# A change to a kernel

A Trainium2 kernel in raw Bass. Each change is traced through the code before it is run; then its result is given, and at the end why.

## The inputs

The reference program's inputs, by name, type and shape:

~~~text
x: float32 [10000, 512]
src: int32 [10000]
dst: int32 [10000]
L0_gnn_W1: float32 [512, 512]
L0_gnn_b1: float32 [512]
L0_gnn_W2: float32 [512, 512]
L0_gnn_b2: float32 [512]
L1_gnn_eps: float32 []
L1_gnn_W1: float32 [512, 512]
L1_gnn_b1: float32 [512]
L1_gnn_W2: float32 [512, 512]
L1_gnn_b2: float32 [512]
L1_gnn_gamma: float32 [512]
L1_gnn_beta: float32 [512]
L2_gnn_W_self: float32 [512, 512]
L2_gnn_b_self: float32 [512]
L2_gnn_W_neigh: float32 [512, 512]
L2_gnn_b_neigh: float32 [512]
L2_gnn_ln_gamma: float32 [512]
L2_gnn_ln_beta: float32 [512]
L3_gnn_W: float32 [512, 1024]
L3_gnn_b: float32 [512]
~~~

## The kernel

This version passes the check below. Parts that the changes do not touch are left out, as marked.

~~~python
from contextlib import ExitStack, contextmanager
import concourse.bass as bass
from concourse import mybir
P = 128
D = 512
C = D // P
EXT = 520
SCALE, BIAS = D, D + 1
SEL = P + 4
SAME, CONT, OPEN, LASTKEY = P, P + 1, P + 2, P + 3
LN_EPS = 1e-5
NOWHERE = 1 << 20
NODES = 10000
F32, F32R, BF16 = mybir.dt.float32, mybir.dt.float32r, mybir.dt.bfloat16
I32, I16 = mybir.dt.int32, mybir.dt.int16
# ... lines 16 to 18 left out
class Tile:
    def __init__(self, k, j, unroll):
        self.k, self.j, self.unroll = k, j, unroll
        self.t = k * unroll + j if j else k * unroll
    def slot(self, ring):
        return (self.t if isinstance(self.t, int) else self.j) % ring
    def use(self, ring):
        if isinstance(self.t, int):
            return self.t // ring
        each = self.unroll // ring
        n = self.k * each if each > 1 else self.k
        return n + self.j // ring if self.j // ring else n
def at(i, u, off, unroll, tiles, stage):
    tile = Tile(i + (u + off) // unroll, (u + off) % unroll, unroll)
    if not isinstance(i, int) or 0 <= tile.t < tiles:
        stage(tile)
def pipeline(eng, groups, lead, drain, body, ahead=2, between=None, first=2):
# ... lines 36 to 44 left out
def wait(eng, sem, value):
    if not isinstance(value, int) or value > 0:
        eng.wait_ge(sem, value)
class Env:
# ... lines 49 to 51 left out
    def sb(self, name, shape, dt):
        return self.ctx.enter_context(self.nc.sbuf_tensor(self.prefix + name, shape, dt))
    def ring(self, name, n, shape, dt):
        return [self.sb(f"{name}{i}", shape, dt) for i in range(n)]
    def ps(self, name, shape, dt=F32):
        return self.ctx.enter_context(self.nc.psum_tensor(self.prefix + name, shape, dt))
    def sem(self, name):
        self.semaphores.append(self.nc.alloc_semaphore(self.prefix + name))
        return self.semaphores[-1]
# ... lines 61 to 67 left out
    def sems(self, name, n):
        return [self.sem(f"{name}{i}") for i in range(n)]
def uses(tiles, ring, s):
    return len(range(s, tiles, ring))
def prepare_orders(nc, io, g):
# ... lines 73 to 81 stand in the diff
    g.empty, g.free = g.listed, held.sb("free", [NT, P], F32)
    g.before_f, g.ones_f = held.sb("beforef", [P, P], F32), held.sb("onesf", [P, P], F32)
    before_f, ones_f, empty, free = g.before_f, g.ones_f, g.empty, g.free
    with ExitStack() as ctx:
        e = Env(nc, ctx, "p_")
        sb, ps, sem = e.sb, e.ps, e.sem
# ... lines 88 to 116 stand in the diff
        s_rowload = {k: sem("s_rowload" + k) for k in KEYS}
        s_iota = sem("s_iota")
        s_v = sem("s_v")
        s_one = sem("s_one")
# ... lines 121 to 124 left out
        with ExitStack() as c1:
            pcount = {k: c1.enter_context(nc.psum_tensor("p_pcount" + k, [P, 512], F32)) for k in KEYS}
            ptr = c1.enter_context(nc.psum_tensor("p_ptr", [P, 512], F32))
            pstart = c1.enter_context(nc.psum_tensor("p_pstart", [P, 512], F32))
            HOT = 8
            block = c1.enter_context(e.block())
            @block.sync
            def _(sp):
# ... lines 133 to 135 left out
                with sp.Fori(0, NT // 2) as t:
                    sp.dma_start(g.h1[bass.ds(t * P, P), :], zero_row[:, 0:D]).then_inc(q_zero, 16)
            @block.gpsimd
            def _(pool):
                pool.iota(iota_i[:, :], pattern=[[1, P]], base=0, channel_multiplier=0).then_inc(s_iota, 1)
                pool.iota(pidx_i[:, :], pattern=[[0, 1]], base=0, channel_multiplier=1).then_inc(s_iota, 1)
                pool.iota(node_i[:, :], pattern=[[P, NT]], base=0, channel_multiplier=1).then_inc(s_iota, 1)
# ... lines 143 to 150 stand in the diff
                pool.affine_select(out=g.ident[:, :], in_=g.ident[:, :], compare_op=ALU.not_equal, fill=1.0,
                                   base=0, pattern=[[-1, P]], channel_multiplier=1).then_inc(s_iota, 1)
            @block.vector
            def _(dve):
                n = [0]
                def step(ins):
                    ins.then_inc(s_v, 1)
                    n[0] += 1
                    dve.wait_ge(s_v, n[0])
# ... lines 160 to 171 left out
                for k in KEYS:
# ... lines 173 to 175 left out
                    step(dve.tensor_scalar(tmp_i[:, :], key_i[k][:, :], P - 1, None, ALU.bitwise_and))
# ... lines 177 to 202 stand in the diff
                    step(dve.tensor_reduce(total[:, :], count[k][:, :], AX.X, ALU.add))
                    step(dve.tensor_scalar(totals[:, :], ones_f[0:NT, :], total[:, 0:1], None, ALU.mult))
                    dve.wait_ge(s_pe, 2 * m + 2)
# ... lines 206 to 218 stand in the diff
                    base = 7 + 2 + 14 + 2
                    pe.wait_ge(s_v, base + m + 1 if m == 0 else base + 2 + 4)
                    pe.transpose(ptr[:, 0:NT], count[k][:, :], g.ident[0:NT, 0:NT]).then_inc(s_pe, 1)
                    pe.wait_ge(s_v, base + 2 + 4 * m + 3)
# ... lines 223 to 229 stand in the diff
            OHhiT = {k: f.ring("ohhit" + k, 2, [NT, P], F32) for k in KEYS}
# ... lines 231 to 245 stand in the diff
            ln = RootNorm(f, "ln", 2, 2)
# ... lines 247 to 258 stand in the diff
                    for row in range(NODES + 1, N + 1, third):
                        sp.dma_start(rows[row:row + third, :], zero_row[0:third, :]).then_inc(q_end, 16)
                def load(T):
                    s = T.slot(RX)
                    wait(sp, q_ext[s // 2], 16 * T.use(RX))
                    sp.dma_start(xt[:, s, 0:D], io.x[bass.ds(T.t * P, P), :]).then_inc(q_x[s], 16)
# ... lines 265 to 269 left out
                def zero(T):
                    sp.dma_start(g.h1[bass.ds((NT + T.t) // 2 * P, P), :], zero_row[:, 0:D]).then_inc(q_zero, 16)
                def body(i):
                    for u in range(0, RX, 2):
                        at(i, u, 0, RX, NT, store)
# ... lines 275 to 286 stand in the diff
                    s = T.slot(2)
                    for k in KEYS:
                        wait(dve, q_look[k], T.t - 1)
                        dve.scalar_tensor_tensor(earlier[k][s][:, :], keyrow[k][:, bass.ds(T.t * P, P)],
# ... lines 291 to 308 stand in the diff
                def aggregate_x(T):
                    ln.aggregate(dve, q_tick, T)
                def scale_x(T):
                    some = slice(T.slot(RX), T.slot(RX) + 2)
                    ln.scales(dve, T, xt[:, some, SCALE], xt[:, some, BIAS])
                def body(i):
                    for u in range(RX):
                        if u % 2:
                            at(i, u, -3, RX, NT, scale_x)
                        at(i, u, 1, RX, ET, before)
# ... lines 319 to 349 stand in the diff
                    s = T.slot(2)
                    for k in KEYS:
                        act.wait_ge(q_acc[k], T.t + 1)
                        wait(act, q_look[k], T.t - 1)
                        nc.scalar.copy(table[k][s][:, :], pbase[k][0:NT, 0:P]).then_inc(q_tab[k], 1)
                def hot(T):
                    s = T.slot(2)
                    for k in KEYS:
                        wait(act, q_hot[k], T.t)
                        act.sem_inc(q_tick, 1)
                        nc.scalar.activation(square[k][:, :], hirow[k][:, bass.ds(T.t * P, P)], ACT.Square,
                                             bias=g.minus_p[0:NT, 0:1]).then_inc(q_square[k], 1)
                    for k in KEYS:
                        act.wait_ge(q_square[k], T.t + 1)
# ... lines 364 to 386 stand in the diff
                    pe.matmul(pbase[k][0:NT, 0:P], g.ident[0:NT, 0:NT], start[k][:, :], start=True, stop=True,
                              skip_group_check=True).then_inc(q_acc[k], 1)
                def look(T):
# ... lines 390 to 411 stand in the diff
        ownerc = {"D": sb("ownercD", [P, NT], F32), "S": g.ownerc}
        selrow = {k: sb("selrow" + k, [NT, SEL], I16) for k in KEYS}
# ... lines 414 to 419 left out
        tmp_t = sb("tmpt", [NT, P], F32)
        tmp_c = sb("tmpc", [P, NT], F32)
        tmp_c2 = sb("tmpc2", [P, NT], F32)
        with ExitStack() as c4:
            f = Env(nc, c4, "o_")
            ptr = {k: f.ps("ptr" + k, [P, 512]) for k in KEYS}
            plast = {k: f.ps("plast" + k, [P, 512]) for k in KEYS}
            prank = f.ps("prank", [P, 512])
            ptips = f.ps("ptips", [P, 512])
            o_v, o_pe, o_q, o_zero, o_high = (f.sem(n) for n in ("o_v", "o_pe", "o_q", "o_zero", "o_high"))
# ... lines 430 to 436 stand in the diff
            def _(dve):
                n = [0]
                def step(ins, mark=None):
                    ins.then_inc(o_v, 1)
                    n[0] += 1
# ... lines 442 to 452 stand in the diff
                    step(dve.tensor_copy(owner[k][:, 0:1], tmp_t[:, 0:1]))
                    step(dve.tensor_tensor(owner[k][:, 1:P], rowT[k][:, 2:P + 1], rowT[k][:, 1:P], ALU.not_equal))
# ... lines 455 to 461 left out
                    step(dve.tensor_copy(tips[k][:, 2:3], back[k][:, 0:1]))
# ... lines 463 to 469 stand in the diff
                    step(dve.tensor_tensor(selrow[k][:, CONT:CONT + 1], tmp_t[:, 0:1], owner[k][:, 0:1], ALU.mult))
                    step(dve.tensor_copy(selrow[k][:, OPEN:OPEN + 1], opens[k][:, :]))
                    step(dve.tensor_copy(selrow[k][:, LASTKEY:LASTKEY + 1], final), "sel" + k)
                for m, k in enumerate(KEYS):
                    dve.wait_ge(o_pe, 4 + 2 * m)
# ... lines 475 to 477 left out
                    step(dve.tensor_tensor_scan(reach[k][:, 1, NT - 1::-1], tiprow[k][:, 3, ::-1], tiprow[k][:, 2, ::-1],
# ... lines 479 to 485 stand in the diff
                    step(dve.tensor_tensor_scan(front[k][:, :], alike[k][:, 0:P], ones_f[0:NT, :], reachc[k][:, 0:1],
# ... lines 487 to 502 left out
                step(dve.tensor_copy(g.degcol[:, :], ptr["D"][:, 2 * NT:3 * NT]))
                step(dve.tensor_scalar(tmp_c[:, :], ptr["S"][:, 2 * NT:3 * NT], 1.0, None, ALU.max))
                step(dve.reciprocal(g.rdeg[:, :], tmp_c[:, :]))
                step(dve.tensor_scalar(empty[:, :], count["S"][:, :], 0.0, None, ALU.is_equal), "empty")
                step(dve.tensor_scalar(free[:, :], owner["S"][:, :], -1.0, 1.0, ALU.mult, ALU.add))
                step(dve.tensor_tensor(free[:, P - 1:P], free[:, P - 1:P], opens["S"][:, :], ALU.subtract), "free")
# ... lines 509 to 515 left out
                step(dve.tensor_scalar(g.minus_key[:, :], g.keycol["D"][:, :], -1.0, None, ALU.mult))
# ... lines 517 to 522 stand in the diff
            @block.gpsimd
            def _(pool):
                for k in KEYS:
                    pool.memset(reach[k][:, 0, 0:1], 0.0)
# ... lines 527 to 537 stand in the diff
                    pe.wait_ge(o_v, marks["tips" + k])
                    if k == "S":
                        pe.wait_ge(o_v, marks["readD"])
                    for q in range(4):
                        ins = pe.transpose(ptips[0:1, q * NT:(q + 1) * NT], tips[k][:, q:q + 1], g.ident[0:NT, 0:NT])
                    ins.then_inc(o_pe, 1)
                pe.wait_ge(o_zero, 2)
                for k in KEYS:
                    pe.wait_ge(o_v, marks["reach" + k])
                    if k == "S":
                        pe.wait_ge(o_v, marks["lengthD"])
                    for q in range(2):
                        ins = pe.transpose(prank[0:NT, 400 + q:401 + q], reach[k][:, q, q:NT + q], g.ident[0:1, 0:1])
                    ins.then_inc(o_pe, 1)
                for k in KEYS:
                    pe.wait_ge(o_v, marks["length" + k])
# ... lines 554 to 568 stand in the diff
                    sp.dma_start(g.seldram[k], selrow[k][:, :]).then_inc(o_sel[k], 16)
                    sp.wait_ge(o_sel[k], 16)
                    sp.dma_start(g.selrows[k][:, :, :], g.seldram[k].partition_broadcast(P)).then_inc(o_bc[k], 16)
                sp.wait_ge(o_v, marks["ownerS"])
                for copy in range(2):
                    sp.dma_start(g.ownerdram[copy], owner["S"][:, :]).then_inc(o_q, 16)
# ... lines 575 to 588 left out
        slot = self.sources[n][0]
# ... lines 590 to 592 left out
        slot = self.sources[n][0]
# ... lines 594 to 614 left out
def carry_in(dve, g, k, T, psum, carry, summed, copied, carried):
    s, now, before, one = T.slot(2), T.j % len(carry), (T.j - 1) % len(carry), bass.ds(T.t, 1)
# ... lines 617 to 622 left out
def product(pe, out, hi, lo, whi, wlo, start, stop, preset=False):
    for c in range(C):
        ins = pe.matmul(out, hi[:, c, :], whi[:, c, :], start=start and c == 0, stop=False, skip_group_check=preset)
        ins = pe.matmul(out, hi[:, c, :], wlo[:, c, :], start=False, stop=False, skip_group_check=preset)
        ins = pe.matmul(out, lo[:, c, :], whi[:, c, :], start=False, stop=stop and c == C - 1,
                        skip_group_check=preset)
    return ins
def straight(groups, lead, drain, body, between=None):
    for i in range(-lead, groups + drain):
        body(i)
        if between and 0 <= i:
            between(i)
def index(g, k, T, n):
    return g.index[k][:, T.t, n:n + 1]
def fetch(pool, out, table, rows):
    return pool.indirect_dma_start(out, None, table, bass.IndirectOffsetOnAxis(ap=rows, axis=0))
def put_rows(pool, table, at_rows, rows, last_row):
    return pool.indirect_dma_start(table, bass.IndirectOffsetOnAxis(ap=at_rows, axis=0), rows, None,
                                   bounds_check=last_row, oob_is_err=False)
class Norm:
    def __init__(self, e, name, moved, group=2, last_parts=()):
        self.last_parts = last_parts
        self.moved, self.group, self.places = moved, group, 2 * group
# ... lines 646 to 656 left out
        for n, (first, size) in enumerate(self.last_parts):
# ... lines 658 to 667 left out
        some = slice(s - self.group + 1, s + 1)
# ... lines 669 to 698 left out
        self.group, self.sets = group, sets
# ... lines 700 to 749 left out
def layer0(nc, io, g, second):
    NT, N, ET = g.NT, g.N, g.tiles
    U = 4
    GR = -(-ET // U)
    QUAD, RING = 8, 16 if second else 4
    LATE = 2
# ... lines 756 to 759 left out
    with ExitStack() as ctx:
        e = Env(nc, ctx, "b_" if second else "a_")
        src, slot, bias = (g.h1, 1, io.L0_b2) if second else (g.xs[0], 0, io.L0_b1)
# ... lines 763 to 766 left out
        G = e.ring("G", U, [P, D if second else EXT], F32)
# ... lines 768 to 791 left out
            place = {k: e.sb("place" + k, [NT, P], F32) for k in "zq"}
            rank_c = {k: e.sb("rankc" + k, [P, NT], F32) for k in "zq"}
            whole, part_i, emptyc = e.sb("whole", [P, NT], I32), e.sb("parti", [P, NT], I32), e.sb("emptyc", [P, NT], F32)
# ... lines 795 to 846 left out
            def body(i):
                if second:
                    for u in range(RING):
                        if u % QUAD == LATE:
                            at(i, u, -QUAD - LATE, RING, EARLY, scales)
                        at(i, u, 4, RING, ET, start_fetch)
                        at(i, u, 2, RING, ET, residual)
                        at(i, u, -QUAD - LATE, RING, EARLY, store)
                else:
                    for u in range(U):
                        at(i, u, -2, U, ET, store)
                        at(i, u, 4, U, ET, start_fetch)
# ... lines 859 to 906 left out
            def hot_column(T):
                s = T.slot(2)
                wait(act, e_hotq, T.t)
                act.sem_inc(tick, 1)
                nc.scalar.activation(column_square[:, :], g.iota_f[:, :], ACT.Square,
                                     bias=g.minus_q[:, bass.ds(T.t, 1)]).then_inc(e_column, 1)
                act.wait_ge(e_column, T.t + 1)
                wait(act, e_pick, T.t - 1)
                nc.scalar.activation(hotq[s][:, :], column_square[:, :], ACT.Relu, bias=one_f[:, 0:1], scale=-1.0)\
                    .then_inc(e_hotq, 1)
# ... lines 917 to 1058 left out
                def step(ins):
                    ins.then_inc(e_fin, 1)
                    n[0] += 1
                    dve.wait_ge(e_fin, n[0])
# ... lines 1063 to 1069 left out
                step(dve.tensor_tensor(g.index["S"][:, 0:ET, 2], picked[:, 0:ET], found[:, 0:ET], ALU.add))
# ... lines 1071 to 1122 left out
            def body(i):
                for u in range(U):
                    at(i, u, 1, U, ET, sum_edges)
                    at(i, u, 0, U, ET, multiply)
                    at(i, u, 0, U, ET, look if second else put)
# ... lines 1128 to 1137 left out
def layer1(nc, io, g):
    NT, N = g.tiles, g.N
    U = 4
    GR = -(-NT // U)
    PAIRS = -(-NT // 2)
    LAST = ((NT - 1, 1),)
    RX = 8
    with ExitStack() as ctx:
# ... lines 1146 to 1153 left out
        G, X = e.ring("G", U, [P, EXT], F32), e.ring("X", U, [P, EXT], F32)
        H = e.ring("H", 2, [P, D], F32)
# ... lines 1156 to 1218 left out
            def body(i):
                for pair in (0, 2):
                    at(i, pair, -2, U, NT, lengths_y)
                    for u in (pair, pair + 1):
                        at(i, u, 4, U, NT, keep_x)
                    at(i, pair, -2, U, NT, scales_x)
                    for u in (pair, pair + 1):
                        at(i, u, -2, U, NT, store)
                    for u in (pair, pair + 1):
                        at(i, u, 8, U, NT, start_fetch)
# ... lines 1229 to 1264 left out
            def body(i):
                for pair in (0, 2):
                    at(i, pair // 2, 1, 2, PAIRS, relu)
                    for u in (pair, pair + 1):
                        at(i, u, 4, U, NT, high_sum)
                    for u in (pair, pair + 1):
                        at(i, u, 6, U, NT, norm_in)
                        at(i, u, 6, U, NT, weigh)
# ... lines 1273 to 1368 left out
            def body(i):
                for pair in (0, 2):
                    at(i, pair // 2, 1, 2, PAIRS, first)
                    for u in (pair, pair + 1):
                        at(i, u, 4, U, NT, sum_edges)
                    for u in (pair, pair + 1):
                        at(i, u, 0, U, NT, second)
            pipeline(pe, GR, 2, 0, body)
def layer2(nc, io, g):
    NT, N = g.tiles, g.N
    U = 8
    R = 4
    GR = -(-NT // U)
    LAST = ((NT - 1, 1),)
    with ExitStack() as ctx:
# ... lines 1384 to 1389 left out
        G, X = e.ring("G", R, [P, EXT], F32), e.ring("X", U, [P, EXT], F32)
# ... lines 1391 to 1453 left out
            def body(i):
                for pair in (0, 2, 4, 6):
                    at(i, pair, -2, U, NT, lengths_y)
                    for u in (pair, pair + 1):
                        at(i, u, 5, U, NT, start_fetch)
                    for u in (pair, pair + 1):
                        at(i, u, 2, U, NT, keep_x)
                    at(i, pair, -2, U, NT, scales_x)
                    for u in (pair, pair + 1):
                        at(i, u, -2, U, NT, store)
# ... lines 1464 to 1486 left out
            def body(i):
                for u in range(U):
                    at(i, u, 1, U, NT, high_own)
                    at(i, u, 1, U, NT, high_sum)
                    at(i, u, 3, U, NT, norm_in)
# ... lines 1492 to 1509 left out
                dve.tensor_scalar(sel[s][:, :], g.selrows["S"][:, one, 0:P], g.keycol["S"][:, one], g.rdeg[:, one],
                                  ALU.is_equal, ALU.mult).then_inc(s_sel, 1)
# ... lines 1512 to 1592 left out
            def body(i):
                for u in range(U):
                    at(i, u, 1, U, NT, sum_edges)
                    at(i, u, 0, U, NT, multiply)
            pipeline(pe, GR, 1, 0, body)
def layer3(nc, io, g):
    NT, N = g.tiles, g.N
    U = 4
    GR = -(-NT // U)
# ... lines 1602 to 1639 left out
            def body(i):
                for u in range(U):
                    at(i, u, -2, U, NT, move_tail)
# ... lines 1643 to 1660 left out
            def body(i):
                for u in range(U):
                    at(i, u, 6, U, NT, start_fetch)
                    at(i, u, 0, U, NT, fetch_x)
                    at(i, u, -3, U, NT, store)
# ... lines 1666 to 1693 left out
            def body(i):
                for u in range(U):
                    at(i, u, -1, U, NT, message)
                    at(i, u, -2, U, NT, keep_tail)
                    at(i, u, 1, U, NT, high)
                    at(i, u, 3, U, NT, norm_in)
# ... lines 1700 to 1723 left out
                dve.scalar_tensor_tensor(carry[s][:, :], carry[before][:, :], g.same["S"][0:1, one], tail0[s][:, :],
                                         ALU.mult, ALU.add).then_inc(s_carry, 1)
# ... lines 1726 to 1729 left out
                dve.scalar_tensor_tensor(psum_o[s][0:1, :], carry[before][:, :], g.cont["S"][0:1, one],
                                         psum_o[s][0:1, :], ALU.mult, ALU.add).then_inc(s_added, 1)
# ... lines 1732 to 1735 left out
            def body(i):
                for u in range(U):
                    at(i, u, -1, U, NT, add_bias)
                    at(i, u, 1, U, NT, low)
                    at(i, u, -1, U, NT, message)
                    at(i, u, -3, U, NT, carry_on)
                    at(i, u, -2, U, NT, combine)
                    at(i, u, 0, U, NT, select)
# ... lines 1744 to 1771 left out
            def body(i):
                for u in range(U):
                    at(i, u, 1, U, NT, turn)
                    at(i, u, -2, U, NT, sum_edges)
                    at(i, u, 0, U, NT, multiply)
# ... lines 1777 to 1786 left out
    NT = N // P
    g = Named()
    g.NT, g.N = NT, N
    def dram(name, shape, dt=F32):
        return nc.dram_tensor(name, shape, dt, kind="Internal").ap()
    g.h1 = dram("h1", [N, D])
    g.xs = [dram(f"x{n}", [N, EXT]) for n in range(1, 4)]
    g.sorted = {k: dram("sorted" + k, [N + P, 4]) for k in "DS"}
# ... lines 1795 to 1799 left out
        parts = e.sb("parts", [P, 8, C, D], F32R)
        g.parts = parts[:, :, :, :].rearrange("p w c n -> p (w c n)")
        g.Whi, g.Wlo = ([parts[:, 2 * slot + half] for slot in range(4)] for half in range(2))
        g.ident = e.sb("ident", [P, P], F32)
        g.hilo = e.sb("hilo", [4, 2], F32)
        g.selrows = {k: e.sb("selrows" + k, [P, NT, SEL], I16) for k in "DS"}
        g.index = {k: e.sb("index" + k, [P, NT, 3], I32) for k in "DS"}
# ... lines 1807 to 1810 left out
        g.iota_f, g.node_f = e.sb("iotaf", [P, P], F32), e.sb("nodef", [P, NT], F32)
        g.pidx, g.minus_p = e.sb("pidx", [P, 1], F32), e.sb("minusp", [P, 1], F32)
# ... lines 1813 to 1828 left out
    N = -(-nodes // (8 * P)) * 8 * P
# ... lines 1830 to 1848 left out
~~~

## The check

Each version is built for the chip and then run in the instruction-level simulator with its race detector on. The run must end, and the outputs must be finite and agree with the reference within bounds. A version can fail by a data race, a semaphore race, a deadlock, NaN or inf, wrong values, a read of memory that it has not written, or a refusal by the build. The simulator fills memory that was never written with NaN and refuses most reads of bytes that still belong to an earlier tile. The race detector takes semaphore waits and drains, with what follows from them, as order. Queue order serves between TensorE's matmuls and transposes, except in the row-tile case below; on another engine it does not order a compute instruction's write after an earlier compute instruction's read, whatever the distance. It also counts as data races, when nothing orders them, two engines on one PSUM bank and 32-partition quadrant, reads included; two matmuls from different row tiles of one tiling mode into one bank and quadrant; and two Pool instructions in which different Q7 cores both read or both write the same 16 partitions, the cores being counted from each operand's start partition. A wait on an engine's compute instruction covers its earlier compute instructions. Most reads of SBUF or PSUM bytes last written under another tensor's name are refused, padding included.

## Change 1, to the kernel above

~~~diff
--- before.py
+++ after.py
@@ -73,9 +73,9 @@
     NT, N = g.NT, g.N
     KEYS = ("D", "S")
     g.tiles = ET = -(-NODES // P)
+    EN = ET * P
     g.same, g.cont = g.keylast, g.keyprev
     g.ownerc, g.unused, g.ownerdram = g.lastc, g.minus_prev, g.lastdram
-    g.sorted = {k: nc.dram_tensor("edges" + k, [N + 3 * P, 4], F32, kind="Internal").ap() for k in KEYS}
     g.xs = [nc.dram_tensor(f"rows{n}", [N + 1, EXT], F32, kind="Internal").ap() for n in range(1, 4)]
     g.hold = ExitStack()
     held = Env(nc, g.hold, "h_")
@@ -88,29 +88,33 @@
         key_i = {k: sb("keyi" + k, [P, NT], I32) for k in KEYS}
         tmp_i = sb("tmpi", [P, NT], I32)
         key_f = {k: sb("keyf" + k, [P, NT], F32) for k in KEYS}
-        ends = sb("ends", [P, NT, 3], F32)
         hi_f = {k: sb("hif" + k, [P, NT], F32) for k in KEYS}
         lo_f = {k: sb("lof" + k, [P, NT], F32) for k in KEYS}
         hi_b, lo_b = ({k: sb(n + k, [P, NT], BF16) for k in KEYS} for n in ("hib", "lob"))
-        hirow = {k: g.parts.bitcast(I16)[0:NT, m * N:(m + 1) * N] for m, k in enumerate(KEYS)}
+        hirow = {k: g.parts.bitcast(I16)[0:NT, m * EN:(m + 1) * EN] for m, k in enumerate(KEYS)}
         iota_i = sb("iotai", [P, P], I32)
         iota_b = sb("iotab", [P, P], BF16)
         pidx_i = sb("pidxi", [P, 1], I32)
         node_i = sb("nodei", [P, NT], I32)
-        ones_b = sb("onesb", [P, 2], BF16)
+        ones_b = sb("onesb", [P, P], BF16)
         before_b = sb("beforeb", [P, P], BF16)
         count = {k: sb("count" + k, [NT, P], F32) for k in KEYS}
         start = {k: sb("start" + k, [NT, P], F32) for k in KEYS}
         colform = sb("colform", [P, NT], F32)
         total = sb("total", [NT, 1], F32)
-        totals = sb("totals", [NT, P], F32)
-        sentinel = sb("sentinel", [P, 4], F32)
+        totals, down = sb("totals", [NT, P], F32), sb("down", [NT, NT], F32)
+        psort = {k: ps("psort" + k, [P, 512]) for k in KEYS}
         c12 = ctx.enter_context(ExitStack())
         first = Env(nc, c12, "q_")
         keyrow = {k: first.sb("keyrow" + k, [P, N], I16) for k in KEYS}
         zero_row = first.sb("zerorow", [P, EXT], F32)
-        OHhi = {"D": g.parts.bitcast(BF16)[:, 2 * N:2 * N + NT * NT].rearrange("p (t h) -> p t h", h=NT),
-                "S": first.sb("ohhiS", [P, NT, NT], BF16)}
+        OHhi = {k: g.parts.bitcast(BF16)[:, 2 * EN + m * (ET * ET + 1):2 * EN + m * (ET * ET + 1) + ET * ET]
+                .rearrange("p (t h) -> p t h", h=ET) for m, k in enumerate(KEYS)}
+        SLOTS = 3
+        hot_hi = {k: first.ring("hothi" + k, SLOTS, [P, NT], F32) for k in KEYS}
+        values = {k: first.ring("values" + k, SLOTS, [P, 2 * P], F32) for k in KEYS}
+        key_up = {k: first.sb("keyup" + k, [P, NT], F32) for k in KEYS}
+        hi_square = first.sb("hisquare", [P, NT], F32)
         OHlo = {k: g.selrows[k][:, :, :].rearrange("p t c -> p (t c)").bitcast(BF16)[:, 0:N]
                 .rearrange("p (t n) -> p t n", n=P) for k in KEYS}
         s_load = sem("s_load")
@@ -143,8 +147,9 @@
                 pool.memset(g.ident[:, :], 0.0).then_inc(s_iota, 1)
                 pool.memset(ones_f[:, :], 1.0)
                 pool.memset(ones_b[:, :], 1.0)
+                for k in KEYS:
+                    pool.memset(count[k][:, :], 0.0)
                 pool.memset(zero_row[:, :], 0.0).then_inc(s_zrow, 1)
-                pool.memset(sentinel[:, :], -1.0)
                 pool.wait_ge(s_iota, 4)
                 pool.dma_start(keyrow["D"][:, :], io.dst.partition_broadcast(P)).then_inc(s_rowload["D"], 16)
                 pool.dma_start(keyrow["S"][:, :], io.src.partition_broadcast(P)).then_inc(s_rowload["S"], 16)
@@ -177,26 +182,31 @@
                     step(dve.tensor_copy(lo_f[k][:, :], tmp_i[:, :]))
                     step(dve.tensor_copy(hi_b[k][:, :], hi_f[k][:, :]))
                     step(dve.tensor_copy(lo_b[k][:, :], lo_f[k][:, :]))
-                for m, k in enumerate(("D", "S", "D")):
-                    dve.tensor_copy(ends[:, :, m], key_i[k][:, :])
-                with dve.Fori(0, NT // HOT) as group:
-                    some = bass.ds(group * HOT, HOT)
+                for k in KEYS:
+                    dve.tensor_scalar(key_up[k][:, :], key_f[k][:, :], 1.0, None, ALU.add)
+                dve.tensor_scalar(down[:, :], g.iota_f[0:NT, 0:NT], g.pidx[0:NT, 0:1], 1.0, ALU.subtract, ALU.is_equal)
+                def one_hot(some, n):
                     for k in KEYS:
-                        for out, part, width in ((OHhi[k], hi_b[k], NT), (OHlo[k], lo_b[k], P)):
-                            shape = [P, HOT, width]
+                        for out, part, width in ((OHhi[k], hi_b[k], ET), (OHlo[k], lo_b[k], P)):
+                            shape = [P, n, width]
                             ins = dve.tensor_tensor(out[:, some, :],
                                                     iota_b[:, 0:width].unsqueeze(1).broadcast_to(shape),
                                                     part[:, some].unsqueeze(2).broadcast_to(shape), ALU.is_equal)
                     ins.then_inc(s_one, 1)
+                with dve.Fori(0, ET // HOT) as group:
+                    one_hot(bass.ds(group * HOT, HOT), HOT)
+                with dve.Fori(0, 2) as part:
+                    dve.wait_ge(s_one, part + ET // HOT)
+                    one_hot(bass.ds(part * (HOT // 2 - 1) + ET // HOT * HOT, HOT // 2), HOT // 2)
                 for k in KEYS:
                     dve.wait_ge(s_rowload[k], 16)
                     step(dve.tensor_scalar(keyrow[k][:, NODES:N], keyrow[k][:, NODES:N], NODES, None, ALU.min))
                     with dve.Fori(0, 4) as quarter:
-                        part = bass.ds(quarter * (N // 4), N // 4)
+                        part = bass.ds(quarter * (EN // 4), EN // 4)
                         dve.tensor_scalar(hirow[k][:, part], keyrow[k][0:NT, part], 7, None, ALU.logical_shift_right)
                 for m, k in enumerate(KEYS):
                     dve.wait_ge(s_cnt, m + 1)
-                    step(dve.tensor_copy(count[k][:, :], pcount[k][0:NT, 0:P]))
+                    step(dve.tensor_copy(count[k][0:ET, :], pcount[k][0:ET, 0:P]))
                 for m, k in enumerate(KEYS):
                     dve.wait_ge(s_pe, 2 * m + 1)
                     step(dve.tensor_copy(colform[:, :], ptr[:, 0:NT]))
@@ -206,13 +216,13 @@
                     step(dve.tensor_copy(start[k][:, :], pstart[0:NT, 0:P]))
             @block.tensor
             def _(pe):
-                for t in range(NT):
+                for t in range(ET):
                     if t % HOT == 0:
-                        pe.wait_ge(s_one, t // HOT + 1)
+                        pe.wait_ge(s_one, t // HOT + (1 if t + HOT <= ET else 2))
                     for k in KEYS:
-                        ins = pe.matmul(pcount[k][0:NT, 0:P], OHhi[k][:, t, :], OHlo[k][:, t, :],
-                                        start=t == 0, stop=t == NT - 1)
-                        if t == NT - 1:
+                        ins = pe.matmul(pcount[k][0:ET, 0:P], OHhi[k][:, t, :], OHlo[k][:, t, :],
+                                        start=t == 0, stop=t == ET - 1)
+                        if t == ET - 1:
                             ins.then_inc(s_cnt, 1)
                 pe.wait_ge(s_iota, 5)
                 for m, k in enumerate(KEYS):
@@ -223,7 +233,7 @@
                     pe.matmul(pstart[0:NT, 0:P], colform[:, :], before_f[:, :], start=True, stop=False)
                     pe.matmul(pstart[0:NT, 0:P], before_f[0:NT, 0:NT], totals[:, :], start=False, stop=True)\
                         .then_inc(s_pe, 1)
-        U, R = 8, 8
+        U = 8
         with ExitStack() as c2:
             f = Env(nc, c2, "r_")
             square = {"D": f.sb("squareD", [NT, P], F32), "S": g.free}
@@ -231,15 +241,18 @@
             earlier = {k: f.ring("earlier" + k, 2, [P, P], BF16) for k in KEYS}
             table = {k: f.ring("table" + k, 2, [NT, P], F32) for k in KEYS}
             picked = {"D": iota_i[:, :].bitcast(F32), "S": f.sb("pickedS", [P, P], F32)}
-            posf = {k: f.ring("posf" + k, 2, [P, 1], F32) for k in KEYS}
-            posi = {k: f.ring("posi" + k, R, [P, 1], I32) for k in KEYS}
-            cargo = {k: f.ring("cargo" + k, R, [P, 4], F32) for k in KEYS}
+            EACH = 8
+            LATE = (ET - 1) // 4 * 4
+            SPLITS = [(first, EACH) for first in range(0, LATE - 4, EACH)] + [(LATE - 4, 4), (LATE, ET - LATE)]
+            place, place_i, part_i = (f.sb(n, [P, 3, 2, EACH], dt) for n, dt in
+                                      (("place", F32), ("placei", I32), ("parti", I32)))
+            hi_part, lo_part = f.sb("hipart", [P, 3, 2, EACH], F32), f.sb("lopart", [P, 3, 2, EACH], F32)
             pbase = {k: f.ps("pbase" + k, [P, 512]) for k in KEYS}
             plook = {k: [f.ps(f"plook{k}{j}", [P, 512]) for j in range(2)] for k in KEYS}
-            q_tab, q_acc, q_square, q_hot, q_early, q_look, q_pick, q_pos, q_ends = (
+            q_tab, q_acc, q_square, q_hot, q_early, q_look, q_pick, q_made, q_late, q_sorted = (
                 {k: f.sem(n + k) for k in KEYS} for n in
-                ("q_tab", "q_acc", "q_square", "q_hot", "q_early", "q_look", "q_pick", "q_pos", "q_ends"))
-            q_moved = {k: f.sems("q_moved" + k, R) for k in KEYS}
+                ("q_tab", "q_acc", "q_square", "q_hot", "q_early", "q_look", "q_pick", "q_made", "q_late", "q_sorted"))
+            q_part, q_split, q_hisquare, q_hihot = (f.sem(n) for n in ("q_part", "q_split", "q_hisquare", "q_hihot"))
             q_tick, q_const, q_end = (f.sem(n) for n in ("q_tick", "q_const", "q_end"))
             RX = 10
             xt = f.sb("xt", [P, RX, EXT], F32)
@@ -247,12 +260,25 @@
             q_x, q_ext = f.sems("q_x", RX), f.sems("q_ext", RX // 2)
             f.semaphores.append(q_zero)
             GR = NT // U
+            OTHER = {"D": "S", "S": "D"}
+            def group(T):
+                return [n for n, (first, size) in enumerate(SPLITS) if first <= T.t < first + size][0]
+            def column(T):
+                n = group(T)
+                return n % 3, T.t - SPLITS[n][0]
+            def make(eng, T, k, hi, signal):
+                m, s, one = KEYS.index(k), T.slot(SLOTS), slice(T.t, T.t + 1)
+                half, j = column(T)
+                wait(eng, q_sorted[k], T.t - SLOTS + 1)
+                lo = lo_part[:, half, m, j:j + 1]
+                if hi:
+                    eng.tensor_scalar(hot_hi[k][s][:, :], g.iota_f[:, 0:NT], hi_part[:, half, m, j:j + 1], None, ALU.is_equal)
+                eng.tensor_scalar(values[k][s][:, 0:P], g.iota_f[:, :], lo, key_up[k][:, one], ALU.is_equal, ALU.mult)
+                eng.tensor_scalar(values[k][s][:, P:2 * P], g.iota_f[:, :], lo, key_f[OTHER[k]][:, one],
+                                  ALU.is_equal, ALU.mult).then_inc(signal, 1)
             block = c2.enter_context(f.block())
             @block.sync
             def _(sp):
-                for k in KEYS:
-                    for row, n in ((P - 1, 1), ((ET + 1) * P, (NT - ET) * P), (N + P, 1)):
-                        sp.dma_start(g.sorted[k][row:row + n, :], sentinel[0:n, :]).then_inc(q_end, 16)
                 third = (N - NODES) // 3
                 sp.dma_start(g.xs[0][N:N + 1, :], zero_row[0:1, :]).then_inc(q_end, 16)
                 for rows in g.xs[1:3]:
@@ -275,12 +301,12 @@
                         for n in range(2):
                             at(i, u + n, 8, RX, NT, load)
                         at(i, u, 0, RX, NT, zero)
-                sp.wait_ge(q_const, 2 * R + 1)
+                sp.wait_ge(q_const, 1)
                 straight(NT // RX, 1, 0, body)
                 for q in range(RX // 2):
                     sp.wait_ge(q_ext[q], 16 * (NT // RX))
                 sp.wait_ge(q_zero, 16 * NT)
-                sp.wait_ge(q_end, 16 * 13)
+                sp.wait_ge(q_end, 16 * 7)
             @block.vector
             def _(dve):
                 def before(T):
@@ -291,18 +317,30 @@
                                                  key_f[k][:, bass.ds(T.t, 1)], before_b[:, :],
                                                  ALU.is_equal, ALU.mult).then_inc(q_early[k], 1)
                 def pick(T):
-                    s, r = T.slot(2), T.slot(R)
-                    for k in KEYS:
+                    s = T.slot(2)
+                    half, j = column(T)
+                    for m, k in enumerate(KEYS):
                         dve.wait_ge(q_look[k], T.t + 1)
                         dve.scalar_tensor_tensor(picked[k][:, :], plook[k][s][:, 0:P], 1.0, OHlo[k][:, bass.ds(T.t, 1), :],
-                                                 ALU.mult, ALU.mult, accum_out=posf[k][s][:, :])\
+                                                 ALU.mult, ALU.mult, accum_out=place[:, half, m, j:j + 1])\
                             .then_inc(q_pick[k], 1)
+                def split(n):
+                    first, size = SPLITS[n]
+                    whole, whole_i, upper, hi, lo = (t[:, n % 3, :, 0:size] for t in
+                                                     (place, place_i, part_i, hi_part, lo_part))
                     for k in KEYS:
-                        dve.wait_ge(q_pick[k], T.t + 1)
-                        wait(dve, q_moved[k][r], 16 * T.use(R))
-                        dve.scalar_tensor_tensor(posi[k][r][:, :], plook[k][s][:, P:P + 1], float(P), posf[k][s][:, :],
-                                                 ALU.add, ALU.add)\
-                            .then_inc(q_pos[k], 1)
+                        dve.wait_ge(q_pick[k], first + size)
+                        if n >= 3:
+                            dve.wait_ge(q_made[k], SPLITS[n - 2][0])
+                    if n >= 3:
+                        dve.wait_ge(q_hihot, SPLITS[n - 2][0])
+                    dve.tensor_copy(whole_i, whole).then_inc(q_part, 1)
+                    dve.wait_ge(q_part, 3 * n + 1)
+                    dve.tensor_scalar(upper, whole_i, 7, None, ALU.logical_shift_right).then_inc(q_part, 1)
+                    dve.wait_ge(q_part, 3 * n + 2)
+                    dve.tensor_copy(hi, upper).then_inc(q_part, 1)
+                    dve.wait_ge(q_part, 3 * n + 3)
+                    dve.scalar_tensor_tensor(lo, hi, float(-P), whole, ALU.mult, ALU.add).then_inc(q_split, 1)
                 def statistics_x(T):
                     dve.wait_ge(q_x[T.slot(RX)], 16 * (T.use(RX) + 1))
                     ln.statistics(dve, T, xt[:, T.slot(RX), 0:D])
@@ -319,31 +357,24 @@
                         at(i, u, 0, RX, ET, pick)
                         at(i, u, 0, RX, NT, statistics_x)
                         at(i, u, 0, RX, NT, aggregate_x)
-                dve.wait_ge(q_const, 2 * R + 1)
+                        for n, (first, size) in enumerate(SPLITS):
+                            if i * RX + u == first + size - 1:
+                                split(n)
+                dve.wait_ge(q_const, 1)
                 straight(NT // RX, 1, 1, body)
+                dve.wait_ge(q_split, len(SPLITS))
+                for t in range(LATE, ET):
+                    for k in KEYS:
+                        make(dve, Tile(0, t, ET), k, k == "D", q_late[k])
             @block.gpsimd
             def _(pool):
-                def move(T):
-                    r = T.slot(R)
-                    for k in KEYS:
-                        pool.wait_ge(q_pos[k], T.t + 1)
-                        pool.wait_ge(q_ends[k], T.t + 1)
-                        pool.sem_inc(q_tick, 1)
-                        pool.indirect_dma_start(g.sorted[k], bass.IndirectOffsetOnAxis(ap=posi[k][r][:, 0:1], axis=0),
-                                                cargo[k][r][:, :], None).then_inc(q_moved[k][r], 16)
-                def body(i):
-                    for u in range(U):
-                        at(i, u, -1, U, ET, move)
-                for k in KEYS:
-                    for s in range(R):
-                        pool.memset(cargo[k][s][:, 2:4], 0.0).then_inc(q_const, 1)
                 pool.memset(ln.eps[:, :], LN_EPS)
                 pool.memset(xt[:, :, BIAS + 1:EXT], 0.0).then_inc(q_const, 1)
-                pool.wait_ge(q_const, 2 * R)
-                straight(GR, 0, 1, body)
-                for k in KEYS:
-                    for s in range(R):
-                        pool.wait_ge(q_moved[k][s], 16 * uses(ET, R, s))
+                for t in range(LATE):
+                    T = Tile(0, t, ET)
+                    pool.wait_ge(q_split, group(T) + 1)
+                    for k in KEYS:
+                        make(pool, T, k, k == "D", q_made[k])
             @block.scalar
             def _(act):
                 def table_of(T):
@@ -364,23 +395,27 @@
                         wait(act, q_look[k], T.t - 1)
                         nc.scalar.activation(OHhiT[k][s][:, :], square[k][:, :], ACT.Relu, bias=ones_f[0:NT, 0:1],
                                              scale=-1.0).then_inc(q_hot[k], 1)
-                def name_ends(T):
-                    r = T.slot(R)
-                    for m, k in enumerate(KEYS):
-                        wait(act, q_moved[k][r], 16 * T.use(R))
-                        act.sem_inc(q_tick, 1)
-                        nc.scalar.copy(cargo[k][r][:, 0:2], ends[:, bass.ds(T.t, 1), m:m + 2]).then_inc(q_ends[k], 1)
+                def hot_column(T):
+                    half, j = column(T)
+                    act.wait_ge(q_split, group(T) + 1)
+                    wait(act, q_hihot, T.t)
+                    nc.scalar.activation(hi_square[:, :], g.iota_f[:, 0:NT], ACT.Square, bias=hi_part[:, half, 1, j:j + 1],
+                                         scale=-1.0).then_inc(q_hisquare, 1)
+                    act.wait_ge(q_hisquare, T.t + 1)
+                    wait(act, q_sorted["S"], T.t - SLOTS + 1)
+                    nc.scalar.activation(hot_hi["S"][T.slot(SLOTS)][:, :], hi_square[:, :], ACT.Relu, bias=ones_f[:, 0:1],
+                                         scale=-1.0).then_inc(q_hihot, 1)
                 def root_x(T):
                     ln.roots(nc, act, T)
                 def body(i):
                     for u in range(U):
                         at(i, u, 0, U, ET, table_of)
                         at(i, u, 1, U, ET, hot)
-                        at(i, u, 0, U, ET, name_ends)
+                        at(i, u, -11, U, ET, hot_column)
                         if u % 2 == 0:
                             at(i, u, -2, U, NT, root_x)
-                act.wait_ge(q_const, 2 * R + 1)
-                straight(GR, 1, 1, body)
+                act.wait_ge(q_const, 1)
+                straight(GR, 1, 2, body)
             @block.tensor
             def _(pe):
                 for k in KEYS:
@@ -390,22 +425,34 @@
                     s = T.slot(2)
                     for k in KEYS:
                         pe.wait_ge(q_tab[k], T.t + 1)
-                        pe.matmul(pbase[k][0:NT, 0:P], OHhi[k][:, bass.ds(T.t, 1), :], OHlo[k][:, bass.ds(T.t, 1), :],
+                        pe.matmul(pbase[k][0:ET, 0:P], OHhi[k][:, bass.ds(T.t, 1), :], OHlo[k][:, bass.ds(T.t, 1), :],
                                   start=False, stop=True, skip_group_check=True).then_inc(q_acc[k], 1)
                     for k in KEYS:
                         pe.wait_ge(q_hot[k], T.t + 1)
-                        wait(pe, q_pos[k], T.t - 1)
-                        pe.matmul(plook[k][s][:, 0:P], OHhiT[k][s][:, :], table[k][s][:, :], start=True, stop=True)
+                        wait(pe, q_pick[k], T.t - 1)
+                        pe.matmul(plook[k][s][:, 0:P], OHhiT[k][s][:, :], table[k][s][:, :], start=True, stop=False)
                         pe.wait_ge(q_early[k], T.t + 1)
-                        pe.matmul(plook[k][s][:, P:P + 1], earlier[k][s][:, :], ones_b[:, 0:1],
-                                  start=True, stop=True, skip_group_check=True).then_inc(q_look[k], 1)
+                        pe.matmul(plook[k][s][:, 0:P], earlier[k][s][:, :], ones_b[:, :],
+                                  start=False, stop=True).then_inc(q_look[k], 1)
+                def sort(T):
+                    s = T.slot(SLOTS)
+                    for k in KEYS:
+                        if T.t < LATE:
+                            pe.wait_ge(q_made[k], T.t + 1)
+                        else:
+                            pe.wait_ge(q_late[k], T.t - LATE + 1)
+                        if k == "S":
+                            pe.wait_ge(q_hihot, T.t + 1)
+                        pe.matmul(psort[k][0:NT, 0:2 * P], hot_hi[k][s][:, :], values[k][s][:, :], start=T.t == 0, stop=T.t == ET - 1,
+                                  skip_group_check=True).then_inc(q_sorted[k], 1)
                 def body(i):
                     for u in range(U):
                         at(i, u, 0, U, ET, look)
-                straight(GR, 0, 0, body)
+                        at(i, u, -12, U, ET, sort)
+                straight(GR, 0, 2, body)
         c12.close()
         scol = {k: sb("scol" + k, [P, 3, NT], F32) for k in KEYS}
-        record = {k: sb("record" + k, [NT, P, 4], F32) for k in KEYS}
+        other = {k: sb("other" + k, [NT, P], F32) for k in KEYS}
         rowT = {k: sb("rowT" + k, [NT, P + 2], F32) for k in KEYS}
         owner = {k: sb("owner" + k, [NT, P], F32) for k in KEYS}
         opens = {k: sb("opens" + k, [NT, 1], F32) for k in KEYS}
@@ -430,7 +477,7 @@
             o_w = f.sem("o_w")
             wstage = f.sb("wstage", [P, C, D], F32)
             o_sel, o_bc = ({k: f.sem(n + k) for k in KEYS} for n in ("o_sel", "o_bc"))
-            o_ld = {k: f.sem("o_ld" + k) for k in KEYS}
+            o_other, o_next = f.sem("o_other"), f.sem("o_next")
             block = c4.enter_context(f.block())
             marks = {}
             @block.vector
@@ -442,11 +489,13 @@
                     if mark:
                         marks[mark] = n[0]
                     dve.wait_ge(o_v, n[0])
+                for k in KEYS:
+                    step(dve.tensor_copy(rowT[k][:, 1:P + 1], psort[k][0:NT, 0:P]), "key" + k)
                 for m, k in enumerate(KEYS):
-                    dve.wait_ge(o_ld[k], 48)
+                    dve.wait_ge(o_next, m + 1)
+                    step(dve.tensor_copy(rowT[k][:, 0:P + 2:P + 1], prank[0:NT, 300 + 2 * m:302 + 2 * m]))
                     key, before, after = rowT[k][:, 1:P + 1], rowT[k][:, 0:1], rowT[k][:, P + 1:P + 2]
                     final = rowT[k][:, P:P + 1]
-                    step(dve.tensor_copy(key, record[k][:, :, 0]))
                     step(dve.tensor_tensor(opens[k][:, :], final, after, ALU.is_equal))
                     step(dve.tensor_scalar(tmp_t[:, :], key, final, opens[k][:, 0:1], ALU.is_equal, ALU.mult))
                     step(dve.tensor_scalar(tmp_t[:, :], tmp_t[:, :], -1.0, 1.0, ALU.mult, ALU.add))
@@ -463,7 +512,7 @@
                     step(dve.tensor_tensor(tips[k][:, 3:4], rowT[k][:, 1:2], after, ALU.is_equal), "tips" + k)
                     step(dve.tensor_copy(tmp_t[:, :], owner[k][:, :]))
                     step(dve.tensor_tensor(tmp_t[:, P - 1:P], tmp_t[:, P - 1:P], opens[k][:, :], ALU.add))
-                    step(dve.scalar_tensor_tensor(tmp_t[:, :], key, 1.0, tmp_t[:, :], ALU.add, ALU.mult))
+                    step(dve.tensor_tensor(tmp_t[:, :], key, tmp_t[:, :], ALU.mult))
                     step(dve.tensor_scalar(selrow[k][:, 0:P], tmp_t[:, :], -1.0, None, ALU.add))
                     step(dve.tensor_tensor(selrow[k][:, SAME:SAME + 1], final, before, ALU.is_equal))
                     step(dve.tensor_tensor(tmp_t[:, 0:1], rowT[k][:, 1:2], before, ALU.is_equal))
@@ -479,7 +528,8 @@
                                                 0.0, ALU.mult, ALU.add), "reach" + k)
                 for m, k in enumerate(KEYS):
                     dve.wait_ge(o_pe, m + 1)
-                    step(dve.tensor_copy(scol[k][:, 0:2, :], ptr[k][:, 0:2 * NT]))
+                    step(dve.tensor_scalar(scol[k][:, 0, :], ptr[k][:, 0:NT], -1.0, None, ALU.add))
+                    step(dve.tensor_copy(scol[k][:, 1, :], ptr[k][:, NT:2 * NT]))
                 for m, k in enumerate(KEYS):
                     dve.wait_ge(o_pe, 7 + m)
                     step(dve.tensor_copy(reachc[k][:, :], prank[0:NT, 400:402]))
@@ -517,6 +567,8 @@
                 step(dve.tensor_scalar(g.unused[:, :], g.selrows["S"][:, :, OPEN], g.ident[:, P - 1:P], None, ALU.mult))
             @block.scalar
             def _(act):
+                for k in KEYS:
+                    nc.scalar.copy(other[k][:, :], psort[k][0:NT, P:2 * P]).then_inc(o_other, 1)
                 act.wait_ge(o_w, 16)
                 for c in range(C):
                     nc.scalar.copy(g.Whi[0][:, c, :], wstage[:, c, :]).then_inc(o_high, 1)
@@ -527,11 +579,16 @@
                     pool.memset(reach[k][:, 1, NT:NT + 1], 0.0).then_inc(o_zero, 1)
             @block.tensor
             def _(pe):
-                for k in KEYS:
-                    pe.wait_ge(o_ld[k], 48)
-                    for q in range(2):
-                        ins = pe.transpose(ptr[k][:, q * NT:(q + 1) * NT], record[k][:, :, q], g.ident[0:NT, 0:NT])
-                    ins.then_inc(o_pe, 1)
+                for m, k in enumerate(KEYS):
+                    pe.wait_ge(o_v, marks["key" + k])
+                    pe.matmul(prank[0:NT, 300 + 2 * m:301 + 2 * m], down[:, :], rowT[k][:, P:P + 1], start=True, stop=True,
+                              skip_group_check=True)
+                    pe.matmul(prank[0:NT, 301 + 2 * m:302 + 2 * m], g.ident[0:NT, 1:NT + 1], rowT[k][:, 1:2],
+                              start=True, stop=True, skip_group_check=True).then_inc(o_next, 1)
+                for m, k in enumerate(KEYS):
+                    pe.transpose(ptr[k][:, 0:NT], rowT[k][:, 1:P + 1], g.ident[0:NT, 0:NT])
+                    pe.wait_ge(o_other, m + 1)
+                    pe.transpose(ptr[k][:, NT:2 * NT], other[k][:, :], g.ident[0:NT, 0:NT]).then_inc(o_pe, 1)
                 for k in KEYS:
                     pe.wait_ge(o_v, marks["owner" + k])
                     pe.transpose(plast[k][:, 0:NT], owner[k][:, :], g.ident[0:NT, 0:NT]).then_inc(o_pe, 1)
@@ -554,15 +611,6 @@
                     pe.transpose(ptr[k][:, 2 * NT:3 * NT], length[k][:, :], g.ident[0:NT, 0:NT]).then_inc(o_pe, 1)
             @block.sync
             def _(sp):
-                for k in KEYS:
-                    sp.dma_start(record[k][:, :, :], g.sorted[k][P:N + P, :].rearrange("(t j) q -> t j q", j=P))\
-                        .then_inc(o_ld[k], 16)
-                    for col, row in ((0, P - 1), (P + 1, 2 * P)):
-                        sp.dma_start(rowT[k][:, col:col + 1],
-                                     g.sorted[k][row:row + N, 0:1].rearrange("(t j) q -> t j q", j=P)[:, 0, :],
-                                     allow_slow_non_contiguous=True).then_inc(o_ld[k], 16)
-                for k in KEYS:
-                    sp.wait_ge(o_ld[k], 48)
                 sp.dma_start(wstage[:, :, :], io.L0_W1.rearrange("(c p) n -> p c n", p=P)).then_inc(o_w, 16)
                 for k in KEYS:
                     sp.wait_ge(o_v, marks["sel" + k])
~~~

### Trace

1. Hunks in order.
- Adds `EN`; drops the regrown `g.sorted`.
- `hirow` now spans `EN`; `OHhi` D and S both sit in `g.parts`; adds `psort` (2 PSUM banks), `down`, rings `hot_hi` and `values` (3 slots), `key_up`, `hi_square`; `ones_b` is widened.
- Pool memsets `count`; the sentinel goes.
- DVE writes `key_up` and `down`; `one_hot` runs 9 groups plus two overlapping halves; `count[0:ET]`.
- PE count loop runs over ET.
- `SPLITS`, `place`, `hi_part`, `lo_part` and new semaphores.
- `make()`; sentinel DMAs go; `q_const` and `q_end` values change.
- `pick`, `split`, late `make` on DVE; `make` on Pool; `hot_column` on ACT; `sort` on PE.
- Last block reads `psort` by DVE and by ACT (`other`); neighbour matmuls into `prank`; record loads go.

2. Numbers. NODES = 10000, N = 10240, NT = 80, ET = 79, EN = 10112, LATE = 76. SPLITS is (0,8) … (64,8), (72,4), (76,3), eleven entries. `g.parts` holds 8·4·512·2 = 32768 two-byte elements. `OHhi` D covers [20224, 26465) and S covers [26466, 32707), both inside and clear of `hirow` (up to 20224). Banks in the second block: 2 `psort` + 2 `pbase` + 4 `plook` = 8. Last block: 2 + 2 + 2 + 1 + 1 = 8. Both fit exactly; any PSUM held by `RootNorm` is in lines left out.

3. `one_hot`. The first loop gives 9 increments for tiles 0 to 71. Part 0 waits `s_one >= 9` and writes tiles 72 to 75. Part 1 waits `s_one >= 10` and writes 75 to 78. Is the double write of tile 75 ordered? The wait on 10 orders it. PE at t = 72 has 72 + 8 > 79, so it waits 9 + 2 = 11 and reads after both parts; t = 64 waits 9. `count` row 79 comes from the Pool memset, covered by `pe.wait_ge(s_iota, 5)` before the transpose. The DVE copy into `count[0:ET]` must follow that memset: it comes after `dve.wait_ge(s_rowload[k], 16)`, whose DMA Pool issues later, and the DVE waits in lines 160 to 175 are left out. This stays open but undecided. The new DVE instructions carry no `step`, so `base = 7 + 2 + 14 + 2` stands.

4. Constants. `q_const` now has one increment, on the `xt` memset, so waits on 1 match. `q_end`: six sentinel DMAs removed, 13 − 6 = 7. Both agree.

5. Cycle question in the second block: does `split(n)` wait on work that needs it? `split(3)` at tile 31 waits `q_made >= 8` and `q_hihot >= 8`. ACT issues `hot_column(7)` at t = 18, after `q_split >= 1` and `q_sorted["S"] >= 5`; `sort(4)` is issued at PE t = 16. `hot_column(8)` at ACT t = 19 needs `split(1)` at tile 15, and `sort(5)` at PE t = 17. PE `look(20)` needs `q_tab >= 21`, issued just after. `sort(8)` at t = 20 needs `make(8)`, which needs `sort(5)`. Last trip: `split(10)` waits `q_hihot >= 64`; `hot_column(63)` is at ACT t = 74, before `table_of(78)`. `q_made >= 64` needs `sort(60)` at PE t = 72. ACT runs to t = 95, offset 11 reaches 84; PE offset 12 reaches 83. All tiles are issued and no cycle forms.

6. Ring reuse. `make` waits `q_sorted[k] >= t − 2` before writing slot t % 3, which covers the matmul of t − 3. Late `make(76)` on DVE waits 74, covering tile 73 in slot 1. `split(n)` overwrites `hi_part[n % 3]` only after group n − 3 is made (`SPLITS[n-2][0]` is the end of that group). `place[n % 3]` is rewritten by `pick` after the read in `split(n-3)`, which `q_part >= 3n + 1` covered. `whole` is read again by the last `scalar_tensor_tensor`, signalled on `q_split`; the later `q_part` waits of `split(n-2)` cover that earlier DVE instruction. `plook` reuse: `q_pick >= t − 1` covers the read of t − 2. Pool operands in `make` all start at partition 0 with 128 partitions, so each core stays on its own 16. These close.

7. Values. `plook` now sums table and earlier count in one group, broadcast over columns by the wide `ones_b`, and the one-hot picks one column. `psort[hi, lo]` gets key + 1 and the other end; unfilled places stay 0, replacing the −1 sentinel plus one. `down[p, j]` is 1 at j = p + 1, giving row j the last key of row j − 1; `ident[:, 1:NT+1]` gives the next row's first key. `scol` subtracts 1 and the `selrow` line drops its +1. Other uses of `key` lie in lines 455 to 502, partly left out.

8. `psort` in the last block. Each `psort[k]` is one bank. The block opens on DVE with `step(dve.tensor_copy(rowT[k][:, 1:P + 1], psort[k][0:NT, 0:P]), "key" + k)`, and on ACT with `nc.scalar.copy(other[k][:, :], psort[k][0:NT, P:2 * P]).then_inc(o_other, 1)`. Both start with D, on partitions 0 to 79, so quadrants 0, 1 and 2 of one bank. Does anything order them? The DVE copy is the first instruction of its stream and has no wait before it. The ACT loop is the first thing after `def _(act):`; `act.wait_ge(o_w, 16)` comes after it. ACT never waits on `o_v`, and `o_other` is waited on by PE only. The columns are disjoint, but the Trainium skill, "PSUM — Partial Sum Buffer", states that a ScalarE read and a VectorE read on one bank and quadrant collide even at different columns. The check counts such a pair as a race, reads included. The pair is unordered on every schedule, for D and again for S.

9. `prank` in the same block. PE writes columns 300 and 301, increments `o_next` to 1, waits `marks["keyS"]` and writes columns 302 and 303. DVE waits `o_next >= 1` and reads `prank[0:NT, 300:302]`. The S matmuls are ordered after the key copies only, not against that read, so PE and DVE meet on one bank and quadrant: a second conflict of the same kind, a few instructions later. `marks` is filled before the PE function is traced, since the vector function is defined first.

10. Weighing. Counts, space and the pipeline of the second block close in the printed lines; the `count` memset order rests on unseen lines and would be a data race too. The first certain fault is the unordered ACT and DVE reads of the `psort` bank at the opening of the last block, followed by the `prank` conflict. The forecast is a failure by a PSUM bank conflict, reported as a data race.

Verdict before the run: it fails with a data race (chance of passing: 5 in 100).

### Result

The version failed with a data race.

~~~text
PsumBankConflict: PSUM bank conflict (core 0): DVE READ(p_psortD) and the earlier Activation READ(p_psortD) both use PSUM bank 0, partitions 0-31, and nothing orders them: the earlier instruction is Activation instruction #673 and engine DVE is only synchronized with Activation instructions through #672.
Prior Instruction I-6967 : ACT TensorCopy out=[dt.float32@p_otherD_set:[[128, 80], [1, 128]]] in=[dt.float32@p_psortD_set+128:[[512, 80], [1, 128]]]  update:S[o_o_other]++1
Current Instruction I-6760 : DVE TensorCopy out=[dt.float32@p_rowTD_set+1:[[130, 80], [1, 128]]] in=[dt.float32@p_psortD_set:[[512, 80], [1, 128]]]  update:S[o_o_v]++1
~~~

## Trying a fix

Step 8: Activation #673 reads `p_psortD` for `o_other`, unordered with the DVE key copy; ACT must wait on each `key` mark. Step 9's `prank` conflict needs both `o_next` increments. Step 7 missed `LASTKEY`, which now stores key plus one; any readers are left out and likely expect key.

~~~diff
--- before.py
+++ after.py
@@ -493,5 +493,5 @@
                     step(dve.tensor_copy(rowT[k][:, 1:P + 1], psort[k][0:NT, 0:P]), "key" + k)
                 for m, k in enumerate(KEYS):
-                    dve.wait_ge(o_next, m + 1)
+                    dve.wait_ge(o_next, 2)
                     step(dve.tensor_copy(rowT[k][:, 0:P + 2:P + 1], prank[0:NT, 300 + 2 * m:302 + 2 * m]))
                     key, before, after = rowT[k][:, 1:P + 1], rowT[k][:, 0:1], rowT[k][:, P + 1:P + 2]
@@ -519,5 +519,5 @@
                     step(dve.tensor_tensor(selrow[k][:, CONT:CONT + 1], tmp_t[:, 0:1], owner[k][:, 0:1], ALU.mult))
                     step(dve.tensor_copy(selrow[k][:, OPEN:OPEN + 1], opens[k][:, :]))
-                    step(dve.tensor_copy(selrow[k][:, LASTKEY:LASTKEY + 1], final), "sel" + k)
+                    step(dve.tensor_scalar(selrow[k][:, LASTKEY:LASTKEY + 1], final, -1.0, None, ALU.add), "sel" + k)
                 for m, k in enumerate(KEYS):
                     dve.wait_ge(o_pe, 4 + 2 * m)
@@ -569,4 +569,5 @@
             def _(act):
                 for k in KEYS:
+                    act.wait_ge(o_v, marks["key" + k])
                     nc.scalar.copy(other[k][:, :], psort[k][0:NT, P:2 * P]).then_inc(o_other, 1)
                 act.wait_ge(o_w, 16)
~~~

ACT reads each `psort` bank after the DVE copy, and DVE reads `prank` after all four neighbour matmuls. Both key copies precede the DVE wait on 2, so no cycle forms, and the step counts stay. `LASTKEY` returns to its old value. Left-out lines may still hold another PSUM conflict or use the shifted key, which is the main risk to a likely pass. Chance of passing: 80 in 100.

The patched version passed the check.

The run confirms that the added order clears the reported race; it was not run on a chip. The patch cures the fault: it orders the two reads of each `psort` bank, and it orders D's neighbour read after S's neighbour matmuls. "ACT must wait on each `key` mark" overstates: a wait by DVE on `o_other` before each key copy would order the pair as well. "Needs both `o_next` increments" overstates too: a bank per key would also do, though the block already holds all eight banks (step 2), so each key's pair would have to go into a bank that is held for something else. No run tested the `prank` and `LASTKEY` hunks alone. That any readers of `LASTKEY` likely expect key is a guess at left-out lines.

## Why change 1 failed

The rule comes from the Trainium skill, "PSUM — Partial Sum Buffer": two engines on one bank and quadrant collide, read against read and disjoint columns included. On a chip, overlapping reads raise `PSUM_COLLISION` and mostly return wrong data; not run.

Before the change the last block read no `psort`: DVE and PE took the records from SBUF, each after `wait_ge(o_ld[k], 48)`, and no neighbour matmul wrote `prank`.

The trace in hindsight. Step 8 decided it. Two statements slip elsewhere. In step 6 the wait that covers the read in `split(n-3)` is that call's own, `q_part >= 3(n − 3) + 1`; the wait on 3n + 1 comes only in `split(n)`, after the picks of group n. In step 7 the 0 in unfilled places equals the −1 sentinel plus one for the key half only; the other end is copied to `scol` unshifted and holds 0 where the sentinel held −1, which the patched version shows to be harmless in this check. Step 7 also leaves out the `LASTKEY` copy of `final`, one too high after the change; whether any reader minds is not shown, since the patch took the one off again.

Step 9's `prank` conflict was never reported by a run, but the patch orders that pair. The failing run got as far as the last block, which settles, for the simulator, step 2's doubt on PSUM held by `RootNorm`, step 3's doubt on the `count` memset order and step 5's search for a cycle. The patched version settles step 7's other unseen uses of `key` for this check. Steps 2, 3 and 7 rested partly on left-out lines and said so.

To carry over. When a change has two engines evacuate different columns of one PSUM tensor, or packs several matmul results into one bank that another engine reads meanwhile, check that semaphore waits or drains order every such pair that shares a bank and quadrant, reads against reads included.
